# A change to a kernel

A Trainium2 kernel in raw Bass. Each change is traced through the code before it is run; then its result is given, and at the end why.

## The inputs

From the reference program:

~~~python
kernel_name = 'mk_adaln_ffn_d1_seqx_r4_c95fc1'
~~~

The reference program's inputs, by name, type and shape:

~~~text
x: float32 [32, 64, 1024]
itok_B_8_3872: int32 [32]
L0_cond_log_dt: float32 [64]
L0_cond_C: float32 [64, 64, 2]
L0_cond_log_A_real: float32 [64, 64]
L0_cond_A_imag: float32 [64, 64]
L0_cond_D: float32 [64]
L0_ffn_gate_qweight: int32 [128, 2752]
L0_ffn_gate_scales: float16 [8, 2752]
L0_ffn_gate_zeros: int32 [8, 344]
L0_ffn_up_qweight: int32 [128, 2752]
L0_ffn_up_scales: float16 [8, 2752]
L0_ffn_up_zeros: int32 [8, 344]
L0_ffn_down_qweight: int32 [344, 1024]
L0_ffn_down_scales: float16 [22, 1024]
L0_ffn_down_zeros: int32 [22, 128]
~~~

## The kernel

This version passes the check below. Parts that the changes do not touch are left out, as marked.

~~~python
from contextlib import ExitStack
import numpy as np
import concourse.bass as bass
from concourse import mybir
F32 = mybir.dt.float32
F32R = mybir.dt.float32r
F16 = mybir.dt.float16
BF16 = mybir.dt.bfloat16
I32 = mybir.dt.int32
U16 = mybir.dt.uint16
ALU = mybir.AluOpType
ACT = mybir.ActivationFunctionType
P = 128
B, H, L = 32, 64, 1024
NS = 64
HID, INTER, PACK, GROUP = 1024, 2752, 8, 128
KT = L // P
HG = 4
NG = H // HG
HC = 16
NHC = H // HC
TOK = B * H
HALF = TOK // 2
HALF_G = NG // 2
KPAD = P + L
POOL_G = 12
TRING = 8
G = 8
NT = 22
TAIL = NT - 1
M_TAIL = INTER - TAIL * P
TILES = 2 * NT
NH = HID // P
ROWS = G * NT
LAG = 11
QRING = 4
TURN_AT, TURN_STEP = 181, 8
TINY = float(2.0 ** -60)
MAGIC = float(1.5 * 2 ** 23)
TWO_PI = 2 * np.pi
# ... lines 41 to 46 left out
PI_BELOW = float(np.nextafter(np.float32(np.pi), np.float32(0)))
C_B, C_A, C_LCOL = 0, 32, 64
C_OFFR, C_OFFR_T, C_OFFL, C_OFFL_T, C_NHPI = 72, 73, 74, 75, 76
C_N = 80
def const_table():
    t = np.zeros((P, C_N), np.float32)
    t[:, C_B:C_B + 32] = np.arange(32)
    t[:, C_A:C_A + 32] = 32 * np.arange(32)
    t[:, C_LCOL:C_LCOL + KT] = P * np.arange(KT)[None, :] + np.arange(P)[:, None]
    real = np.arange(P) < NS
    t[:, C_OFFR] = np.where(real, np.pi / 2, 0)
    t[:, C_OFFR_T] = np.where(real, 0.25, 0)
    t[:, C_OFFL] = np.where(real, np.pi / 2, np.pi)
    t[:, C_OFFL_T] = np.where(real, 0.25, 0.5)
    t[:, C_NHPI] = -np.pi / 2
    return t
def shift_table():
    return (4 * (np.arange(P) % PACK)).astype(np.int32)[:, None]
class Count:
    def __init__(self, sem):
        self.sem, self.n = sem, 0
    def inc(self, ins):
        ins.then_inc(self.sem, 1)
        self.n += 1
    def value(self):
        return self.n
def is_tail(tau):
    return tau % NT == TAIL
def full_before(tau):
    return tau - tau // NT
def turns_before(n):
    return sum(TURN_AT + TURN_STEP * j < n for j in range(4))
def down_at(tau, hid):
    n = NH * tau + hid
    return n + turns_before(n)
def turn_at(hf, j):
    if hf == 0:
        return TURN_AT + TURN_STEP * j + 1 + j
    return NH * TILES + 4 + j
def load_at(m, tau):
    if m in ("g", "u"):
        return "gu".index(m) if tau == 0 else 2 * tau + full_before(tau) - 1 + "gu".index(m)
    ahead = 0 if tau + 1 == TILES else 1 if is_tail(tau + 1) else 2
    return 2 * tau + full_before(tau + 1) + 1 + ahead
def build_program(nc, x, itok, log_dt, C, log_A, A_imag, D, gq, gs, gz, uq, us, uz, dq, ds, dz,
                  ctab, stab, ident_in, out):
    kpad = nc.dram_tensor("kernel_padded", (H, KPAD), F32, kind="Internal").ap()
    zscr = nc.dram_tensor("zeros_plus_one", (3, ROWS, P), BF16, kind="Internal").ap()
    with ExitStack() as ctx:
        def sb(name, shape, dt=F32):
            return ctx.enter_context(nc.sbuf_tensor(name, shape, dt))
        def sem(name):
            return ctx.enter_context(nc.semaphore(name))
        pair = [ctx.enter_context(nc.psum_tensor(f"pair{i}", [P, 2, 512], F32)) for i in range(4)]
# ... lines 101 to 104 left out
        shifts = sb("shifts", [P, 1], I32)
        ident16 = sb("ident16", [P, P], F16)
        with ExitStack() as over:
            def sbo(name, shape, dt=F32):
                return over.enter_context(nc.sbuf_tensor(name, shape, dt))
# ... lines 110 to 117 left out
            with ExitStack() as early:
                def sbe(name, shape, dt=F32):
                    return early.enter_context(nc.sbuf_tensor(name, shape, dt))
# ... lines 121 to 140 left out
            with ExitStack() as once:
                par_h = once.enter_context(nc.sbuf_tensor("par_h", [H, 4, 2, NS], F32))
# ... lines 143 to 152 left out
        with ExitStack() as half_2:
            y2 = half_2.enter_context(nc.sbuf_tensor("y2", [P, KT, HALF], F32))
# ... lines 155 to 158 left out
        mid_h = sb("mid_h", [P, 2, HALF], F32R)
        mid_l = sb("mid_l", [P, 2, HALF], F32R)
        w = {m: [None, sb(f"w{m}1", [P, G, P], F32R)] for m in ("g", "u")}
        w["d"] = [sb("wd0", [P, HID], F32R), None]
        q_in = [sb(f"q_in{i}", [P, G, P], I32) for i in range(2)]
        w["g"][0], w["u"][0] = sb("wg0", [P, G, P], F32R), sb("wu0", [P, G, P], F32R)
        z_in = [sb(f"z_in{i}", [P, G, P], BF16) for i in range(2)]
# ... lines 166 to 187 left out
        q_loaded = [sem(f"q_loaded{i}") for i in range(QRING)]
        q_shifted, centered = sem("q_shifted"), sem("centered")
        gate_mm, gate_scaled, up_mm, up_scaled = sem("gate_mm"), sem("gate_scaled"), sem("up_mm"), sem("up_scaled")
        mid_done, midh_done, midl_done = sem("mid_done"), sem("midh_done"), sem("midl_done")
        down_mm, down_taken = sem("down_mm"), sem("down_taken")
        x2_cast, x2_split = sem("x2_cast"), sem("x2_split")
        o16_done = [sem("o16_done0"), sem("o16_done1")]
        x_fin_in = [sem(f"x_fin_in{i}") for i in range(8)]
        out_ready, out_stored = sem("out_ready"), [sem(f"out_stored{i}") for i in range(4)]
        gate_ps, down_ps, up_ps = pair[0], [pair[1], pair[2]], pair[3]
        def x_rows(g):
            return bass.AP(x.tensor, g * (HG * L), [[H * L, B], [L, HG], [1, L]])
        def x_slot(hf, tt):
            if hf == 1 and tt >= 4:
                return q_in[tt - 4][:].rearrange("p g n -> p (g n)").bitcast(F32)
            return x_fin[:, tt % 4, :]
        block = ctx.enter_context(nc.Block())
        @block.sync
        def _(sp):
            sp.dma_start(logs[:, 0:1], log_dt.rearrange("(h o) -> h o", o=1)).then_inc(logs_in, 16)
            sp.dma_start(logs[:, 1:1 + NS], log_A).then_inc(logs_in, 16)
            sp.dma_start(len_i[:], bass.AP(itok.tensor, 0, [[1, B], [0, HG], [1, 1]])).then_inc(len_in, 16)
            sp.dma_start(ai_in[:], A_imag).then_inc(par_in, 16)
            sp.dma_start(x_in[:, 0, :], x_rows(0)).then_inc(x_loaded[0], 16)
# ... lines 212 to 214 left out
            sp.dma_start(tab[:], ctab).then_inc(tab_in, 16)
            sp.dma_start(lens_i[:], bass.AP(itok.tensor, 0, [[0, P], [1, B]])).then_inc(lens_in, 16)
            for g in range(1, 4):
                sp.dma_start(x_in[:, g, :], x_rows(g)).then_inc(x_loaded[g], 16)
            for g in range(4, NG):
                if g - 4 < POOL_G:
                    sp.wait_ge(rev_ready, g - 3)
                else:
                    sp.wait_ge(rev_ready_dve, g - 3 - POOL_G)
                sp.dma_start(x_in[:, g % 4, :], x_rows(g)).then_inc(x_loaded[g % 4], 16)
            sp.wait_ge(zero_stored, 16)
            def store_kernels(hc):
                dst = bass.AP(kpad.tensor, hc * (HC * KPAD) + P, [[32, 32], [KPAD, HC], [1, 32]])
                sp.dma_start(dst, k_sb[:]).then_inc(k_stored, 16)
            def load_toeplitz(g):
                for hh in range(HG):
                    slot = HG * (g % 2) + hh
                    if g >= 2:
                        sp.wait_ge(conv_mm, (g - 2) * HG + hh + 1)
                    src = bass.AP(kpad.tensor, (g * HG + hh) * KPAD + 1, [[1, P], [1, L]])
                    sp.dma_start(toep[:, slot, :], src).then_inc(t_loaded[slot], 16)
            def load_rows():
                sp.wait_ge(rows_clear, 2)
                for m, s in ((0, gs), (1, us)):
                    sp.dma_start(s_rows[:, m, 0, :],
                                 bass.AP(s.tensor, 0, [[P, 16], [INTER, G], [1, P]])).then_inc(rows_in, 16)
                    sp.dma_start(s_rows[0:5 * G, m, 1, :],
                                 bass.AP(s.tensor, 16 * P, [[P, 5], [INTER, G], [1, P]])).then_inc(rows_in, 16)
                    sp.dma_start(s_rows[5 * G:6 * G, 0, 1, M_TAIL * m:M_TAIL * m + M_TAIL],
                                 bass.AP(s.tensor, TAIL * P, [[INTER, G], [1, M_TAIL]])).then_inc(rows_in, 16)
                sp.dma_start(s_rows[:, 2, 0, :], bass.AP(ds.tensor, 0, [[P, P], [1, P]])).then_inc(rows_in, 16)
                sp.dma_start(s_rows[0:ROWS - P, 2, 1, :],
                             bass.AP(ds.tensor, P * P, [[P, ROWS - P], [1, P]])).then_inc(rows_in, 16)
                zw, row = P // PACK, INTER // PACK
                for m, z in ((0, gz), (1, uz)):
                    sp.dma_start(z_rows[:, m, 0, :],
                                 bass.AP(z.tensor, 0, [[zw, 16], [row, G], [1, zw]])).then_inc(rows_in, 16)
                    sp.dma_start(z_rows[0:5 * G, m, 1, :],
                                 bass.AP(z.tensor, 16 * zw, [[zw, 5], [row, G], [1, zw]])).then_inc(rows_in, 16)
                    sp.dma_start(z_rows[5 * G:6 * G, 0, 1, zw // 2 * m:zw // 2 * m + zw // 2],
                                 bass.AP(z.tensor, TAIL * zw, [[row, G], [1, zw // 2]])).then_inc(rows_in, 16)
                sp.dma_start(z_rows[:, 2, 0, :], bass.AP(dz.tensor, 0, [[zw, P], [1, zw]])).then_inc(rows_in, 16)
                sp.dma_start(z_rows[0:ROWS - P, 2, 1, :],
                             bass.AP(dz.tensor, P * zw, [[zw, ROWS - P], [1, zw]])).then_inc(rows_in, 16)
            sp.dma_start(shifts[:], stab).then_inc(shifts_in, 16)
            load_rows()
            sp.wait_ge(k_sb_ready, 1)
            store_kernels(0)
            sp.wait_ge(rev_ready, POOL_G)
            sp.wait_ge(rev_ready_dve, NG - POOL_G)
            sp.wait_ge(k_stored, 16)
            load_toeplitz(0)
            sp.wait_ge(u_turned, NG)
            load_toeplitz(1)
            sp.wait_ge(z_ready, 1)
            for part, n in ((0, P), (1, ROWS - P)):
                sp.dma_start(zscr[:, P * part:P * part + n, :].rearrange("m r n -> r m n"),
                             z_one[0:n, :, part, :]).then_inc(z_stored, 16)
            for hc in range(NHC):
                for q in range(4):
                    g = hc * 4 + q
                    if q == 2 and hc < NHC - 1:
                        sp.wait_ge(k_sb_ready, hc + 2)
                        store_kernels(hc + 1)
                        sp.wait_ge(k_stored, hc * 16 + 32)
                    if g + 2 < NG:
                        load_toeplitz(g + 2)
            loads = 0
            def load_weights(m, tau):
                nonlocal loads
                hf, t = divmod(tau, NT)
                slot, n = loads % QRING, P
                if loads >= QRING:
                    sp.wait_ge(centered, loads - QRING + 1)
                loads += 1
                rows = 16 * INTER
                if m == "d":
                    n = M_TAIL if t == TAIL else P
                    sp.dma_start(q_in[slot][0:n].rearrange("p g n -> p (g n)"),
                                 bass.AP(dq.tensor, 16 * t * HID, [[HID, n // PACK], [0, PACK], [1, HID]])
                                 ).then_inc(q_loaded[slot], 16)
                elif t == TAIL:
                    for e, q in ((0, gq), (1, uq)):
                        for g in range(G):
                            sp.dma_start(q_in[slot][:, g, M_TAIL * e:M_TAIL * e + M_TAIL],
                                         bass.AP(q.tensor, P * t + rows * g,
                                                 [[INTER, 16], [0, PACK], [1, M_TAIL]])
                                         ).then_inc(q_loaded[slot], 16)
                else:
                    q = gq if m == "g" else uq
                    for g in range(G):
                        sp.dma_start(q_in[slot][:, g, :],
                                     bass.AP(q.tensor, P * t + rows * g, [[INTER, 16], [0, PACK], [1, P]])
                                     ).then_inc(q_loaded[slot], 16)
                sp.dma_start(z_in[slot][0:n].rearrange("p g n -> p (g n)"),
                             bass.AP(zscr.tensor, ("gud".index(m) * ROWS + G * t) * P, [[0, n], [1, G * P]])
                             ).then_inc(q_loaded[slot], 16)
            def load_x(hf, tt):
                sp.dma_start(x_slot(hf, tt), x_rows(hf * HALF_G + tt)).then_inc(x_fin_in[tt if hf else tt % 4], 16)
            def store_out(hf, tt):
                dst = bass.AP(out.tensor, (hf * HALF_G + tt) * (HG * L), [[H * L, B], [L, HG], [1, L]])
                sp.dma_start(dst, x_slot(hf, tt)).then_inc(out_stored[tt % 4], 16)
            sp.wait_ge(k_mm, NHC)
            sp.wait_ge(z_stored, 32)
            load_weights("g", 0)
            load_weights("u", 0)
            sp.wait_ge(y_ready, 2 * NG)
            sp.wait_ge(x1_split, HALF_G)
            for tau in range(TILES):
                if tau + 1 < TILES:
                    load_weights("g", tau + 1)
                    if not is_tail(tau + 1):
                        load_weights("u", tau + 1)
                load_weights("d", tau)
                if tau == NT + 1:
                    sp.wait_ge(x2_split, KT)
                    for tt in range(4):
                        load_x(0, tt)
                if NT + 3 <= tau < NT + 7:
                    for tt in range(2 * (tau - NT - 3), 2 * (tau - NT - 3) + 2):
                        if tt % 2 == 0:
                            sp.wait_ge(out_ready, tt // 2 + 1)
                        else:
                            sp.wait_ge(down_taken, turn_at(0, tt // 2) + 1)
                        store_out(0, tt)
                        if 2 <= tt < 6:
# ... lines 341 to 344 left out
            for tt in range(4):
                load_x(1, tt)
            sp.wait_ge(centered, loads)
            for tt in range(4, HALF_G):
                load_x(1, tt)
            for tt in range(HALF_G):
                if tt % 2 == 0:
                    sp.wait_ge(out_ready, 4 + tt // 2 + 1)
                else:
                    sp.wait_ge(down_taken, turn_at(1, tt // 2) + 1)
                store_out(1, tt)
# ... lines 356 to 358 left out
        def _(pool):
            pool.iota(iota_l[:], [[1, L]], base=0, channel_multiplier=0,
                      allow_small_or_imprecise_dtypes=True).then_inc(const_ready, 1)
            pool.memset(zero[:], 0.0).then_inc(const_ready, 1)
            pool.memset(s_rows[:], 1.0).then_inc(rows_clear, 1)
            pool.memset(z_rows[:], 0).then_inc(rows_clear, 1)
            pool.wait_ge(const_ready, 2)
            pool.dma_start(kpad[:, 0:P], zero[:]).then_inc(zero_stored, 16)
            pool.wait_ge(mask_ready, 1)
            for g in range(POOL_G):
                pool.wait_ge(x_loaded[g % 4], g // 4 * 16 + 16)
                if g >= 4:
                    pool.wait_ge(u_turned, g - 3)
                pool.tensor_tensor(x_rev[:, g % 4, :].rearrange("p (c l) -> p c l", c=KT)[:, :, ::-1],
                                   x_in[:, g % 4, :].rearrange("p (c l) -> p c l", c=KT),
                                   mask_row[:].rearrange("p (c l) -> p c l", c=KT), ALU.mult
                                   ).then_inc(rev_ready, 1)
            for g in range(HALF_G):
                pool.wait_ge(x1_cast, g + 1)
                here = slice(P * g, P * g + P)
                pool.tensor_tensor(xs[:, 1, :, here], y_nat[:, g % 2], xs[:, 0, :, here].bitcast(F32), ALU.subtract
                                   ).then_inc(x1_split, 1)
            def split_mid(tau):
                n = M_TAIL if is_tail(tau) else P
                pool.wait_ge(mid_done, tau + 1)
                if tau >= 2:
                    pool.wait_ge(down_mm, down_at(tau - 2, NH - 1) + 1)
                whole = sil[0:n].rearrange("p a b -> p (a b)")
                pool.tensor_copy(mid_h[0:n, tau % 2], whole).then_inc(midh_done, 1)
                pool.wait_ge(midh_done, tau + 1)
                pool.tensor_tensor(mid_l[0:n, tau % 2], whole, mid_h[0:n, tau % 2].bitcast(F32), ALU.subtract
                                   ).then_inc(midl_done, 1)
            def split_x2(kt):
                pool.wait_ge(x2_cast, kt + 1)
                pool.tensor_tensor(xs[:, 1, kt, :], y2[:, kt, :], xs[:, 0, kt, :].bitcast(F32), ALU.subtract
                                   ).then_inc(x2_split, 1)
            def cast_out(hid):
                pool.wait_ge(x2_split, KT)
                pool.wait_ge(down_taken, down_at(TAIL, hid) + 1)
                pool.tensor_copy(o16[:, hid, :], acc[:, hid, :]).then_inc(o16_done[0], 1)
            for tau in range(TILES):
                if tau == TAIL:
                    for kt in range(4):
                        split_x2(kt)
                split_mid(tau)
                if tau == TAIL:
                    for kt in range(4, KT):
                        split_x2(kt)
                    for hid in range(3):
                        cast_out(hid)
                if tau == NT:
                    for hid in range(3, NH):
                        cast_out(hid)
        @block.scalar
        def _(act):
            act.wait_ge(f_args, 1)
            act.activation(exp_are[:], are_arg[:], ACT.Exp).then_inc(f_done, 1)
            act.wait_ge(f_args, 2)
            act.activation(sn[:], arg_s[:], ACT.Sin).then_inc(f_done, 1)
            act.wait_ge(f_args, 3)
            act.activation(cs[:], arg_c[:], ACT.Sin).then_inc(f_done, 1)
            def functions_right(hc):
                act.wait_ge(f_args, hc * 5 + 4)
                act.activation(e_r[:], e_r[:], ACT.Exp).then_inc(f_done, 1)
                act.wait_ge(f_args, hc * 5 + 5)
                act.activation(e_l[:], e_l[:], ACT.Exp).then_inc(f_done, 1)
                act.wait_ge(f_args, hc * 5 + 6)
                act.activation(s_r[:], s_r[:], ACT.Sin).then_inc(f_done, 1)
            def functions_left(hc):
                act.wait_ge(f_args, hc * 5 + 7)
                act.activation(p_1[:], p_1[:], ACT.Sin).then_inc(f_done, 1)
                act.wait_ge(f_args, hc * 5 + 8)
                act.activation(p_2[:], p_2[:], ACT.Sin, bias=tab[:, C_NHPI:C_NHPI + 1]).then_inc(f_done, 1)
            def take_turned(g):
                act.wait_ge(u_turned, g + 1)
                for k in range(2):
                    act.copy(u_all[:, g, 4 * k:4 * k + 4, :].rearrange("p c (h b) -> p c h b", h=HG),
                             turn_ps[g % 2][k].rearrange("p (c b h) -> p c h b", c=4, h=HG)).then_inc(u_all_ready, 1)
# ... lines 437 to 444 left out
            for hc in range(NHC):
                for q in range(4):
                    g = hc * 4 + q
                    if hc < NHC - 1 and q == 0:
                        functions_right(hc + 1)
                    if hc < NHC - 1 and q == 1:
                        functions_left(hc + 1)
                    if g < HALF_G:
                        act.wait_ge(y_ready, 2 * g + 2)
                        act.copy(xs[:, 0, :, P * g:P * g + P], y_nat[:, g % 2]).then_inc(x1_cast, 1)
            def scale_gate(tau, g):
                hf, t = divmod(tau, NT)
                for tb in range(2):
                    act.wait_ge(gate_mm, 2 * (G * tau + g) + tb + 1)
                    act.activation(gate_ps[:, tb, :], gate_ps[:, tb, :], ACT.Copy,
                                   scale=ratio[:, 0, G * t + g:G * t + g + 1]).then_inc(gate_scaled, 1)
            def take_gate(tau):
                hf, t = divmod(tau, NT)
                if tau:
                    act.wait_ge(midl_done, tau)
                n, to = (M_TAIL, P - M_TAIL) if t == TAIL else (P, 0)
                for tb in range(2):
                    act.wait_ge(gate_mm, 2 * (G * tau + G - 1) + tb + 1)
                    act.activation(sil[to:to + n, tb, :], gate_ps[0:n, tb, :], ACT.Silu,
                                   scale=ratio[0:n, 0, G * t + G - 1:G * t + G]).then_inc(gate_scaled, 1)
            def scale_up(tau, g):
                hf, t = divmod(tau, NT)
                for tb in range(2):
                    act.wait_ge(up_mm, 2 * (G * full_before(tau) + g) + tb + 1)
                    act.activation(up_ps[:, tb, :], up_ps[:, tb, :], ACT.Copy,
                                   scale=ratio[:, 1, G * t + g:G * t + g + 1]).then_inc(up_scaled, 1)
            for tau in range(TILES):
                for g in range(G):
                    if g < G - 1:
                        scale_gate(tau, g)
                    else:
                        take_gate(tau)
                    if tau == TAIL:
                        act.copy(xs[:, 0, g, :], y2[:, g, :]).then_inc(x2_cast, 1)
                    if g < G - 1 and not is_tail(tau):
                        scale_up(tau, g)
            for hid in range(NH):
                act.wait_ge(down_taken, down_at(TILES - 1, hid) + 1)
                act.copy(o16[:, hid, :], acc[:, hid, :]).then_inc(o16_done[1], 1)
        @block.vector
        def _(dve):
            step = Count(dve_step)
            def do(*steps):
                for ins in steps:
                    step.inc(ins)
                dve.wait_ge(dve_step, step.value())
            def col(i):
                return tab[:, i:i + 1]
# ... lines 498 to 502 left out
            def times(out_, a_, b_):
                return dve.tensor_tensor(out_, a_, b_, ALU.mult)
            def fma(out_, a_, c, b_):
                return dve.scalar_tensor_tensor(out=out_, in0=a_, scalar=c, in1=b_, op0=ALU.mult, op1=ALU.add)
            def series(p, r):
                yield dve.tensor_scalar(p, r, 1 / 5040.0, None, ALU.mult)
                for c in (1 / 720.0, 1 / 120.0, 1 / 24.0, 1 / 6.0, 0.5, 1.0):
                    yield dve.scalar_tensor_tensor(out=p, in0=p, scalar=c, in1=r, op0=ALU.add, op1=ALU.mult)
# ... lines 511 to 561 left out
            do(times(t1[:], cr, zr[:]), times(t2[:], ci, zi[:]), times(t3[:], cr, zi[:]), times(em1[:], ci, zr[:]))
            do(dve.tensor_tensor(t1[:], t1[:], t2[:], ALU.subtract), dve.tensor_tensor(t3[:], t3[:], em1[:], ALU.add))
            for n in range(2):
                dve.tensor_copy(par_h[:, 0, n, :], are[:]).then_inc(par_ready, 1)
# ... lines 566 to 570 left out
            def wide(v, hc):
                return bass.AP(par[:].tensor, hc * HC + v * H, [[4 * H, P], [1, HC], [0, 32]])
            def exponents(c0):
                return bass.AP(tab[:].tensor, c0, [[C_N, P], [0, HC], [1, 32]])
            def arguments(hc):
                if hc:
                    dve.wait_ge(lr_ready, hc)
                    dve.wait_ge(k_mm, hc)
                dve.tensor_tensor(e_r[:], wide(0, hc), exponents(C_B), ALU.mult).then_inc(f_args, 1)
                dve.tensor_tensor(e_l[:], wide(0, hc), exponents(C_A), ALU.mult).then_inc(f_args, 1)
                dve.tensor_tensor(th_r[:], wide(1, hc), exponents(C_B), ALU.mult)
                do(dve.tensor_tensor(th_l[:], wide(1, hc), exponents(C_A), ALU.mult))
            def reduce(arg, th, off, off_t):
                do(dve.tensor_scalar(turns[:], th[:], 1 / TWO_PI, col(off_t), ALU.mult, ALU.add))
                do(dve.tensor_scalar(turns[:], turns[:], MAGIC, MAGIC, ALU.add, ALU.subtract))
                do(fma(arg[:], turns[:], -PI1, th[:]))
                do(fma(arg[:], turns[:], -PI2, arg[:]))
                do(fma(arg[:], turns[:], -PI3, arg[:]))
                do(dve.tensor_scalar(arg[:], arg[:], col(off), PI_BELOW, ALU.add, ALU.min))
            def reduce_right():
                reduce(s_r, th_r, C_OFFR, C_OFFR_T)
                dve.tensor_scalar(s_r[:], s_r[:], -PI_BELOW, None, ALU.max).then_inc(f_args, 1)
            def reduce_left():
                reduce(p_1, th_l, C_OFFL, C_OFFL_T)
                do(dve.tensor_scalar(p_1[:], p_1[:], -PI_BELOW, None, ALU.max))
                do(dve.scalar_tensor_tensor(out=p_2[:], in0=p_1[:], scalar=-1.0, in1=p_1[:], op0=ALU.mult, op1=ALU.max))
                dve.sem_inc(f_args, 2)
            def combine(hc):
                dve.wait_ge(f_done, hc * 5 + 8)
                dve.tensor_tensor(right[:], e_r[:], s_r[:], ALU.mult)
                do(dve.tensor_tensor(p_1[:], p_1[:], wide(2, hc), ALU.mult))
                do(dve.tensor_tensor(p_2[:], p_2[:], wide(3, hc), ALU.mult))
                do(dve.tensor_tensor(p_1[:], p_1[:], p_2[:], ALU.subtract))
                dve.tensor_tensor(left[:], p_1[:], e_l[:], ALU.mult).then_inc(lr_ready, 1)
            def take_kernel(hc):
                dve.wait_ge(k_mm, hc + 1)
                if hc > 0:
                    dve.wait_ge(k_stored, hc * 16)
                do(dve.tensor_copy(k_sb[:], k_ps[0:32, :].rearrange("p (h b) -> p h b", h=HC)))
                d_piece = bass.AP(d_row[:].tensor, hc * HC, [[H, 1], [1, HC], [1, 1]])
                dve.tensor_tensor(k_sb[0:1, :, 0:1], k_sb[0:1, :, 0:1], d_piece, ALU.add).then_inc(k_sb_ready, 1)
            def mask_input(g):
                dve.wait_ge(x_loaded[g % 4], g // 4 * 16 + 16)
                dve.wait_ge(u_turned, g - 3)
                dve.tensor_tensor(x_rev[:, g % 4, :].rearrange("p (c l) -> p c l", c=KT)[:, :, ::-1],
                                  x_in[:, g % 4, :].rearrange("p (c l) -> p c l", c=KT),
                                  mask_row[:].rearrange("p (c l) -> p c l", c=KT), ALU.mult).then_inc(rev_ready_dve, 1)
            def take_conv(g):
                if 2 <= g < HALF_G:
                    dve.wait_ge(x1_split, g - 1)
                for k in range(2):
                    here = 0 if g < HALF_G else P * (g - HALF_G)
                    rows = y_nat[:, g % 2] if g < HALF_G else y2[:]
                    dve.wait_ge(conv_mm, g * HG + 2 * k + 2)
                    dve.tensor_tensor(
                        rows[:, :, here:here + P].rearrange("p c (b h) -> p h c b", h=HG)[:, 2 * k:2 * k + 2],
                        conv_ps[g % 2][k].rearrange("p (h c b) -> p h c b", h=2, c=KT),
                        bass.AP(mask_t[:].tensor, 0, [[KT * B, P], [0, 2], [B, KT], [1, B]]),
                        ALU.mult).then_inc(y_ready, 1)
            def unpack_rows():
                dve.wait_ge(rows_in, 16 * 16)
                words = z_rows[:].bitcast(U16).rearrange("p m a w -> p (m a w)")
                raw = z_one[:].bitcast(U16).rearrange("p m a n -> p (m a n)")
                for a in range(4):
                    ins = dve.tensor_scalar(raw.rearrange("p (w a) -> p w a", a=4)[:, :, a], words, 4 * a, 15,
                                            ALU.logical_shift_right, ALU.bitwise_and)
                do(ins)
                dve.tensor_scalar(z_one[:].rearrange("p m a n -> p (m a n)"), raw, 1.0, None, ALU.add
                                  ).then_inc(z_ready, 1)
                do(dve.tensor_scalar(s_none[:], s_rows[:, 0:2], 0.0, TINY, ALU.is_equal, ALU.mult))
                dve.tensor_copy(s_full[:, 2], s_rows[:, 2]).then_inc(s_ready, 1)
                dve.tensor_tensor(s_full[:, 0:2], s_rows[:, 0:2], s_none[:], ALU.add).then_inc(s_ready, 1)
            def take_scales():
                dve.wait_ge(s_turned, 1)
                do(dve.tensor_copy(s_turn[:, 0:2], s_ps[0].rearrange("p (m r) -> p m r", m=2)[:, :, 0:ROWS]))
                do(dve.tensor_copy(s_turn[:, 2], s_ps[1][:, 0:ROWS]))
                do(dve.reciprocal(s_inv, s_turn[:, 0:2]))
                by_group = [v.rearrange("p m (t g) -> p (m t) g", g=G) for v in (ratio[:], s_turn[:, 0:2], s_inv)]
                do(dve.tensor_tensor(by_group[0][:, :, 0:G - 1], by_group[1][:, :, 0:G - 1], by_group[2][:, :, 1:G],
                                     ALU.mult),
                   dve.tensor_copy(by_group[0][:, :, G - 1:G], by_group[1][:, :, G - 1:G]),
                   dve.tensor_copy(s_down[:], s_turn[:, 2]))
            loads = 0
            def shift_weights(n=P):
                nonlocal loads
                slot = loads % QRING
                slot_loads = loads // QRING
                dve.wait_ge(q_loaded[slot], q_due[slot])
                loads += 1
                dve.tensor_scalar(q_in[slot][0:n], q_in[slot][0:n], shifts[0:n, 0:1], 15,
                                  ALU.logical_shift_right, ALU.bitwise_and).then_inc(q_shifted, 1)
            q_due = [0] * QRING
            def shift(m, tau):
                n = M_TAIL if m == "d" and is_tail(tau) else P
                parts = 2 if m == "d" else 2 * G + 1 if is_tail(tau) else G + 1
                q_due[loads % QRING] += 16 * parts
                shift_weights(n)
            def center(m, tau):
                slot = (loads - 1) % QRING
                n = M_TAIL if m == "d" and is_tail(tau) else P
                if tau >= 2 and m == "g":
                    dve.wait_ge(gate_mm, 2 * G * (tau - 1))
                if tau >= 2 and m == "u":
                    dve.wait_ge(up_mm, 2 * G * full_before(tau - 1))
                if tau >= 2 and m == "d":
                    dve.wait_ge(down_mm, down_at(tau - 2, NH - 1) + 1)
                dve.wait_ge(q_shifted, loads)
                to = w[m][tau % 2][0:n]
                q, z = q_in[slot][0:n], z_in[slot][0:n]
                if m == "d":
                    q, z = q.rearrange("p g n -> p (g n)"), z.rearrange("p g n -> p (g n)")
                dve.tensor_tensor(to, q, z, ALU.subtract).then_inc(centered, 1)
            def multiply(tau):
                hf, t = divmod(tau, NT)
                dve.wait_ge(gate_scaled, 2 * G * (tau + 1))
                if t == TAIL:
                    n0 = P - M_TAIL
                    dve.scalar_tensor_tensor(out=sil[0:M_TAIL], in0=gate_ps[n0:P],
                                             scalar=ratio[n0:P, 0, G * t + G - 1:G * t + G], in1=sil[n0:P],
                                             op0=ALU.mult, op1=ALU.mult).then_inc(mid_done, 1)
                else:
                    dve.wait_ge(up_mm, 2 * G * (full_before(tau) + 1))
                    dve.scalar_tensor_tensor(out=sil[:], in0=up_ps[:], scalar=ratio[:, 1, G * t + G - 1:G * t + G],
                                             in1=sil[:], op0=ALU.mult, op1=ALU.mult).then_inc(mid_done, 1)
            def take_down(tau, hid):
                hf, t = divmod(tau, NT)
                at = down_at(tau, hid)
                ps = down_ps[at % 2][:].rearrange("p a b -> p (a b)")
                scale = s_down[:, NH * t + hid:NH * t + hid + 1]
                dve.wait_ge(down_mm, at + 1)
                if t == 0:
                    if hf == 1:
                        dve.wait_ge(o16_done[0], hid + 1)
                    dve.tensor_scalar(acc[:, hid, :], ps, scale, None, ALU.mult).then_inc(down_taken, 1)
                else:
                    dve.wait_ge(down_taken, down_at(tau - 1, hid) + 1)
                    dve.scalar_tensor_tensor(out=acc[:, hid, :], in0=ps, scalar=scale, in1=acc[:, hid, :],
                                             op0=ALU.mult, op1=ALU.add).then_inc(down_taken, 1)
            def finish(hf, j):
                at = turn_at(hf, j)
                dve.wait_ge(down_mm, at + 1)
                for i in range(2):
                    tt = 2 * j + i
                    dve.wait_ge(x_fin_in[tt if hf else tt % 4], 48 if hf and tt < 4 else 16 if hf else 16 * (tt // 4 + 1))
                    to = x_slot(hf, tt)
                    dve.tensor_tensor(to, down_ps[at % 2][:, i, :].bitcast(F16), to, ALU.add
                                      ).then_inc(out_ready if i == 0 else down_taken, 1)
            arguments(0)
            reduce_right()
# ... lines 720 to 732 left out
            for hc in range(NHC):
                for q in range(4):
                    g = hc * 4 + q
                    last = hc == NHC - 1
                    if q == 0 and not last:
                        arguments(hc + 1)
                        reduce_right()
                    if q == 1 and not last:
                        reduce_left()
                    if q == 2 and not last:
                        take_kernel(hc + 1)
                    if q == 1 and not last:
                        combine(hc + 1)
                    take_conv(g)
                    if g == 3:
                        take_scales()
                    if last and q in (1, 2):
                        m = "gu"[q - 1]
                        if q == 1:
# ... lines 752 to 754 left out
            for tau in range(TILES):
                for g in range(G):
                    if g == 0 and tau:
                        multiply(tau - 1)
                    n = G * tau + g - LAG
                    if n >= 0:
                        take_down(n // NH, n % NH)
                    if TURN_AT <= n < TURN_AT + 4 * TURN_STEP and (n - TURN_AT) % TURN_STEP == 0:
                        finish(0, (n - TURN_AT) // TURN_STEP)
                    if tau + 1 < TILES:
                        if g == 1:
                            shift("g", tau + 1)
                        if g == 2:
                            center("g", tau + 1)
                        if not is_tail(tau + 1):
                            if g == 3:
                                shift("u", tau + 1)
# ... lines 772 to 783 left out
        def _(pe):
            pe.wait_ge(tab_in, 32)
            def turn(g):
                if g < POOL_G:
                    pe.wait_ge(rev_ready, g + 1)
                else:
                    pe.wait_ge(rev_ready_dve, g - POOL_G + 1)
                if g >= 2:
                    pe.wait_ge(u_all_ready, g * 2 - 2)
                for c in range(KT):
                    mm = pe.transpose(turn_ps[g % 2][c // 4][:, P * (c % 4):P * (c % 4) + P],
                                      x_rev[:, g % 4, P * c:P * c + P], ident[:])
                mm.then_inc(u_turned, 1)
            for g in range(4):
                turn(g)
            pe.wait_ge(par_ready, 8)
            for v in range(4):
                mm = pe.transpose(par_ps[:, v * H:(v + 1) * H], par_h[:, v, :, :].rearrange("p n s -> p (n s)"),
                                  ident[0:H, 0:H])
            mm.then_inc(par_turned, 1)
            for g in range(4, POOL_G):
                turn(g)
            def multiply_kernel(hc):
                pe.wait_ge(lr_ready, hc + 1)
                if hc:
                    pe.wait_ge(k_sb_ready, hc)
                for h in range(HC):
                    mm = pe.matmul(k_ps[0:32, 32 * h:32 * h + 32], left[:, h, :], right[:, h, :],
                                   start=True, stop=True)
                mm.then_inc(k_mm, 1)
            def convolve(hc, q):
                g, half_ = hc * 4 + q, q % 2
                for hh in range(HG):
                    if q == 2 and hh == 1 and hc < NHC - 1:
                        multiply_kernel(hc + 1)
                    n = HG * g + hh
                    slot, k = n % TRING, hh // 2
                    pe.wait_ge(t_loaded[slot], 16 * (n // TRING + 1))
                    if hh % 2 == 0 and g >= 2:
                        pe.wait_ge(y_ready, g * 2 + k - 3)
                    base = 256 * (hh % 2)
                    for d in range(KT):
                        mm = pe.matmul(
                            conv_ps[half_][k][:, base + B * d:base + 256],
                            toep[:, slot, P * d:P * d + P],
                            u_all[:, g, 0:KT - d, B * hh:B * hh + B],
                            start=(d == 0), stop=(d == KT - 1))
                    mm.then_inc(conv_mm, 1)
            def turn_scales():
                pe.wait_ge(s_ready, 2)
                for m in range(3):
                    to = s_ps[m // 2][:, 256 * (m % 2):256 * (m % 2) + ROWS]
                    pe.transpose(to[:, 0:P], s_full[:, m, 0, :], ident[:])
                    mm = pe.transpose(to[:, P:ROWS], s_full[0:ROWS - P, m, 1, :], ident[0:ROWS - P, 0:ROWS - P])
                mm.then_inc(s_turned, 1)
            multiply_kernel(0)
            for g in range(POOL_G, NG):
                turn(g)
            pe.wait_ge(u_all_ready, 2 * NG)
            for hc in range(NHC):
                for q in range(4):
                    convolve(hc, q)
                    if hc == 0 and q == 2:
                        turn_scales()
            def gate(tau, g):
                hf, t = divmod(tau, NT)
                if g == 0:
                    pe.wait_ge(centered, load_at("g", tau) + 1)
                    if tau == 0:
                        pe.wait_ge(x1_split, HALF_G)
                    if tau and is_tail(tau - 1):
                        pe.wait_ge(mid_done, tau)
                if tau == NT:
                    pe.wait_ge(x2_split, g + 1)
                for tb in range(2):
                    if G * tau + g:
                        pe.wait_ge(gate_scaled, 2 * (G * tau + g) - 1 + tb)
                    for part in range(2):
                        mm = pe.matmul(gate_ps[:, tb, :], w["g"][tau % 2][:, g, :],
                                       xs[:, part, g, 512 * tb:512 * tb + 512],
                                       start=g == 0 and part == 0, stop=part == 1, skip_group_check=g > 0)
                    mm.then_inc(gate_mm, 1)
            def up(tau, g):
                if g == 0:
                    pe.wait_ge(centered, load_at("u", tau) + 1)
                    if tau:
                        pe.wait_ge(mid_done, tau)
                for tb in range(2):
                    if g:
                        pe.wait_ge(up_scaled, 2 * ((G - 1) * full_before(tau) + g) - 1 + tb)
                    for part in range(2):
                        mm = pe.matmul(up_ps[:, tb, :], w["u"][tau % 2][:, g, :],
                                       xs[:, part, g, 512 * tb:512 * tb + 512],
                                       start=g == 0 and part == 0, stop=part == 1, skip_group_check=g > 0)
                    mm.then_inc(up_mm, 1)
            def down(tau, hid):
                n, at = M_TAIL if is_tail(tau) else P, down_at(tau, hid)
                if hid == 0:
                    pe.wait_ge(centered, load_at("d", tau) + 1)
                    pe.wait_ge(midl_done, tau + 1)
                if at >= 2:
                    pe.wait_ge(down_taken, at - 1)
                for tb in range(2):
                    for part, mid in enumerate((mid_h, mid_l)):
                        mm = pe.matmul(down_ps[at % 2][:, tb, :], w["d"][tau % 2][0:n, P * hid:P * hid + P],
                                       mid[0:n, tau % 2, 512 * tb:512 * tb + 512], start=part == 0, stop=part == 1)
                mm.then_inc(down_mm, 1)
            def turn_out(hf, j):
                at = turn_at(hf, j)
                if j == 0:
                    pe.wait_ge(o16_done[hf], NH)
                    pe.wait_ge(ident16_ready, 1)
                pe.wait_ge(down_taken, at - 1)
                for i in range(2):
                    to = down_ps[at % 2][:, i, :].bitcast(F16)
                    for hid in range(NH):
                        mm = pe.transpose(to[:, P * hid:P * hid + P],
                                          o16[:, hid, P * (2 * j + i):P * (2 * j + i) + P], ident16[:])
                mm.then_inc(down_mm, 1)
            pe.wait_ge(y_ready, 2 * NG)
            for tau in range(TILES):
                for g in range(G):
                    gate(tau, g)
                    n = G * tau + g - LAG
                    if n >= 0:
                        down(n // NH, n % NH)
                    if TURN_AT <= n < TURN_AT + 4 * TURN_STEP and (n - TURN_AT) % TURN_STEP == 0:
                        turn_out(0, (n - TURN_AT) // TURN_STEP)
                    if not is_tail(tau):
                        up(tau, g)
            for n in range(G * TILES - LAG, G * TILES):
                down(n // NH, n % NH)
            for j in range(4):
                turn_out(1, j)
_INS = ["x", "itok_B_8_3872", "L0_cond_log_dt", "L0_cond_C", "L0_cond_log_A_real", "L0_cond_A_imag", "L0_cond_D",
        "L0_ffn_gate_qweight", "L0_ffn_gate_scales", "L0_ffn_gate_zeros",
        "L0_ffn_up_qweight", "L0_ffn_up_scales", "L0_ffn_up_zeros",
        "L0_ffn_down_qweight", "L0_ffn_down_scales", "L0_ffn_down_zeros"]
def kernel(**inputs):
# ... lines 923 to 926 left out
    def give(name, a):
        arrays[name] = a
        args.append(nc.dram_tensor(name, a.shape, mybir.dt.from_np(a.dtype), kind="ExternalInput").ap())
# ... lines 930 to 934 left out
    args.append(nc.dram_tensor("out_0_dram", (B, H, L), F32, kind="ExternalOutput").ap())
# ... lines 936 to 939 left out
~~~

## The check

Each version is built for the chip and then run in the instruction-level simulator with its race detector on. The run must end, and the outputs must be finite and agree with the reference within bounds. A version can fail by a data race, a semaphore race, a deadlock, NaN or inf, wrong values, a read of memory that it has not written, or a refusal by the build. The simulator fills memory that was never written with NaN and refuses most reads of bytes that still belong to an earlier tile.

## Change 1, to the kernel above

~~~diff
--- before.py
+++ after.py
@@ -283,15 +283,19 @@
             def load_weights(m, tau):
                 nonlocal loads
                 hf, t = divmod(tau, NT)
-                slot, n = loads % QRING, P
+                slot = loads % QRING
                 if loads >= QRING:
                     sp.wait_ge(centered, loads - QRING + 1)
                 loads += 1
                 rows = 16 * INTER
-                if m == "d":
-                    n = M_TAIL if t == TAIL else P
-                    sp.dma_start(q_in[slot][0:n].rearrange("p g n -> p (g n)"),
-                                 bass.AP(dq.tensor, 16 * t * HID, [[HID, n // PACK], [0, PACK], [1, HID]])
+                if m == "d" and t == TAIL:
+                    for part in range(2):
+                        sp.dma_start(q_in[slot][M_TAIL * part:M_TAIL * part + M_TAIL].rearrange("p g n -> p (g n)"),
+                                     bass.AP(dq.tensor, 16 * t * HID, [[HID, M_TAIL // PACK], [0, PACK], [1, HID]])
+                                     ).then_inc(q_loaded[slot], 16)
+                elif m == "d":
+                    sp.dma_start(q_in[slot][:].rearrange("p g n -> p (g n)"),
+                                 bass.AP(dq.tensor, 16 * t * HID, [[HID, P // PACK], [0, PACK], [1, HID]])
                                  ).then_inc(q_loaded[slot], 16)
                 elif t == TAIL:
                     for e, q in ((0, gq), (1, uq)):
@@ -306,8 +310,8 @@
                         sp.dma_start(q_in[slot][:, g, :],
                                      bass.AP(q.tensor, P * t + rows * g, [[INTER, 16], [0, PACK], [1, P]])
                                      ).then_inc(q_loaded[slot], 16)
-                sp.dma_start(z_in[slot][0:n].rearrange("p g n -> p (g n)"),
-                             bass.AP(zscr.tensor, ("gud".index(m) * ROWS + G * t) * P, [[0, n], [1, G * P]])
+                sp.dma_start(z_in[slot][:].rearrange("p g n -> p (g n)"),
+                             bass.AP(zscr.tensor, ("gud".index(m) * ROWS + G * t) * P, [[0, P], [1, G * P]])
                              ).then_inc(q_loaded[slot], 16)
             def load_x(hf, tt):
                 sp.dma_start(x_slot(hf, tt), x_rows(hf * HALF_G + tt)).then_inc(x_fin_in[tt if hf else tt % 4], 16)
@@ -386,8 +390,10 @@
                 whole = sil[0:n].rearrange("p a b -> p (a b)")
                 pool.tensor_copy(mid_h[0:n, tau % 2], whole).then_inc(midh_done, 1)
                 pool.wait_ge(midh_done, tau + 1)
-                pool.tensor_tensor(mid_l[0:n, tau % 2], whole, mid_h[0:n, tau % 2].bitcast(F32), ALU.subtract
-                                   ).then_inc(midl_done, 1)
+                low = mid_h[M_TAIL:P, tau % 2] if is_tail(tau) else mid_l[:, tau % 2]
+                pool.tensor_tensor(low, whole, mid_h[0:n, tau % 2].bitcast(F32), ALU.subtract).then_inc(midl_done, 1)
+                if is_tail(tau):
+                    pool.wait_ge(midl_done, tau + 1)
             def split_x2(kt):
                 pool.wait_ge(x2_cast, kt + 1)
                 pool.tensor_tensor(xs[:, 1, kt, :], y2[:, kt, :], xs[:, 0, kt, :].bitcast(F32), ALU.subtract
@@ -651,23 +657,20 @@
                    dve.tensor_copy(by_group[0][:, :, G - 1:G], by_group[1][:, :, G - 1:G]),
                    dve.tensor_copy(s_down[:], s_turn[:, 2]))
             loads = 0
-            def shift_weights(n=P):
+            def shift_weights():
                 nonlocal loads
                 slot = loads % QRING
-                slot_loads = loads // QRING
                 dve.wait_ge(q_loaded[slot], q_due[slot])
                 loads += 1
-                dve.tensor_scalar(q_in[slot][0:n], q_in[slot][0:n], shifts[0:n, 0:1], 15,
+                dve.tensor_scalar(q_in[slot][:], q_in[slot][:], shifts[:, 0:1], 15,
                                   ALU.logical_shift_right, ALU.bitwise_and).then_inc(q_shifted, 1)
             q_due = [0] * QRING
             def shift(m, tau):
-                n = M_TAIL if m == "d" and is_tail(tau) else P
-                parts = 2 if m == "d" else 2 * G + 1 if is_tail(tau) else G + 1
+                parts = (1 if m == "d" else G) * (1 + is_tail(tau)) + 1
                 q_due[loads % QRING] += 16 * parts
-                shift_weights(n)
+                shift_weights()
             def center(m, tau):
                 slot = (loads - 1) % QRING
-                n = M_TAIL if m == "d" and is_tail(tau) else P
                 if tau >= 2 and m == "g":
                     dve.wait_ge(gate_mm, 2 * G * (tau - 1))
                 if tau >= 2 and m == "u":
@@ -675,8 +678,7 @@
                 if tau >= 2 and m == "d":
                     dve.wait_ge(down_mm, down_at(tau - 2, NH - 1) + 1)
                 dve.wait_ge(q_shifted, loads)
-                to = w[m][tau % 2][0:n]
-                q, z = q_in[slot][0:n], z_in[slot][0:n]
+                to, q, z = w[m][tau % 2][:], q_in[slot][:], z_in[slot][:]
                 if m == "d":
                     q, z = q.rearrange("p g n -> p (g n)"), z.rearrange("p g n -> p (g n)")
                 dve.tensor_tensor(to, q, z, ALU.subtract).then_inc(centered, 1)
@@ -877,16 +879,18 @@
                                        start=g == 0 and part == 0, stop=part == 1, skip_group_check=g > 0)
                     mm.then_inc(up_mm, 1)
             def down(tau, hid):
-                n, at = M_TAIL if is_tail(tau) else P, down_at(tau, hid)
+                at = down_at(tau, hid)
                 if hid == 0:
                     pe.wait_ge(centered, load_at("d", tau) + 1)
                     pe.wait_ge(midl_done, tau + 1)
                 if at >= 2:
                     pe.wait_ge(down_taken, at - 1)
+                parts = (mid_h,) if is_tail(tau) else (mid_h, mid_l)
                 for tb in range(2):
-                    for part, mid in enumerate((mid_h, mid_l)):
-                        mm = pe.matmul(down_ps[at % 2][:, tb, :], w["d"][tau % 2][0:n, P * hid:P * hid + P],
-                                       mid[0:n, tau % 2, 512 * tb:512 * tb + 512], start=part == 0, stop=part == 1)
+                    for part, mid in enumerate(parts):
+                        mm = pe.matmul(down_ps[at % 2][:, tb, :], w["d"][tau % 2][:, P * hid:P * hid + P],
+                                       mid[:, tau % 2, 512 * tb:512 * tb + 512],
+                                       start=part == 0, stop=part == len(parts) - 1)
                 mm.then_inc(down_mm, 1)
             def turn_out(hf, j):
                 at = turn_at(hf, j)
~~~

### Trace

1. The diff, hunk by hunk. No judgement yet.
- `load_weights`: the tail "d" load becomes two 64-row DMAs into `q_in[slot]` on `q_loaded[slot]`. The `z_in` load always covers 128 partitions, and `n` disappears.
- `split_mid`: in a tail, the low part goes to `mid_h[M_TAIL:P, tau % 2]` instead of `mid_l`, with an extra Pool wait on `midl_done`.
- `shift_weights`/`shift`: always 128 partitions, with a new formula for `parts`.
- `center`: always 128 partitions of `w`, `q_in` and `z_in`.
- `down`: in a tail, one matmul per bank over 128 rows with `mid_h` alone; otherwise two as before.

2. Constants. TAIL = 21, and M_TAIL = 2752 - 21·128 = 64. Tails are tau = 21 and tau = 43, both with tau % 2 = 1. So P - M_TAIL = 64 = M_TAIL, and `mid_h[M_TAIL:P]` has exactly 64 partitions.

3. Does the doubled "d" load fetch the right rows? Part 0 writes partitions 0..63 and part 1 writes 64..127. Both take `16 * t * HID`, which is packed row 336 = 2688/8, with 8 rows each repeated 8 times, giving 64 rows of 1024 words. Sizes match: destination [64, 1024], source 8·8·1024. Partition 64+p needs the nibble of partition p. `shift_table` gives 4·(p % 8), and 64 is a multiple of 8, so the shifts agree. Packed row 343 is the last of 344, so nothing runs out of bounds. Both halves therefore hold the same 64 weight rows.

4. Are the zeros right in the upper half? The source is row `2 * ROWS + 8 * 21` = 520 of the flattened 528, eight rows of 128, i.e. 1024 values ending at row 527. The `[0, P]` step repeats them on every partition. All 64 tail rows lie in group 21, so every partition needs those same values. This is the shape that full "d" tiles already use.

5. Semaphore counts. Can the wait pass early or hang? SP issues these parts: full "d" 1+1 = 2, tail "d" 2+1 = 3, full "g"/"u" 8+1 = 9, tail "g" 16+1 = 17. The new formula gives (1)(1)+1 = 2, (1)(2)+1 = 3, 8+1 = 9 and 8·2+1 = 17. A tail "u" never occurs (`if not is_tail(tau + 1)`). Since `q_due[slot]` accumulates, a tail "d" now adds 48 on both sides, and all later targets on that slot move equally. Could increments from the slot's next load help meet the wait? SP refills a slot only after `centered` reaches `loads - QRING + 1`. DVE raises that after its `q_loaded` wait for the earlier load, so the full sum always means that all of this load's DMAs landed. The Trainium skill warns about several DMAs on one semaphore only where an intermediate value is trusted, and none is here.

6. Overwriting slots. The upper 64 partitions of `q_in[slot]` and `z_in[slot]` are now written in a tail "d" load. Their previous reader was `center` of four loads before, covered by the same `centered` wait. `shift_weights` then reads 128 partitions, all loaded under step 3. For a tail "g", columns 0..63 and 64..127 are both loaded on all partitions, unchanged. The definitions of slots 2 and 3 are left out; full tiles already use all 128 partitions of each.

7. `center` for tail "d": `to` is `w["d"][1][:]`, [128, 1024], against `q` and `z` rearranged to [128, 1024]. The previous reader is `down(19, ·)`, covered by `dve.wait_ge(down_mm, down_at(tau - 2, NH - 1) + 1)`. `w["d"][1]` is defined in left-out lines, but odd full tiles such as tau = 19 already use its 128 rows. `q_shifted` and `centered` each still rise by one per load, so `load_at` holds. The left-out calls of `shift` and `center` keep their signatures.

8. `split_mid(21)`. Pool waits `mid_done` ≥ 22 and `down_mm` for `down(19, 7)`, whose matmuls were the last readers of `mid_h[:, 1]`. It copies `sil[0:64]` into `mid_h[0:64, 1]` and waits `midh_done` ≥ 22. It then subtracts: inputs `sil[0:64]` and `mid_h[0:64, 1]`, output `mid_h[64:128, 1]`. Shapes are [64, 1024] three times. Do input and output overlap? No: partitions 0..63 against 64..127. Is the write overdue against a reader of the upper half? The same `down_mm` wait covers it, since `down(19)` read all 128 rows.

9. Is that operand legal on Pool? Both inputs start at partition 0, the output at 64, all in SBUF, each stepping one row in dim 0; starts fall on 32-partition boundaries. The output dtype stays F32R as for `mid_l`. The Trainium skill describes each Q7 core as serving its own 16 partitions in ordinary elementwise work and does not say that a shifted output is refused. Its warning, that a Pool instruction reading partitions a different core wrote needs a completion wait, supposes such accesses can occur, and waits stand on both sides: `midh_done` before, `pool.wait_ge(midl_done, tau + 1)` after. A residual doubt remains about the builder.

10. The added wait: can it stall? `midl_done` rises by exactly one per tau from the instruction just before, so at tau = 21 it reaches 22 unaided. The following `split_x2(4..7)` and `cast_out` are only delayed; nothing that the subtract needs comes after them on Pool.

11. `down(21, hid)`. PE waits `centered` and `midl_done` ≥ 22. The subtract follows the completed copy, so that value covers both halves of `mid_h`. Weights are [128, 128], moving is `mid_h[:, 1, 512·tb ..]`, [128, 512], output one bank. `parts` has length 1, so `start` and `stop` are both true and `mm` is assigned. The sum is Σ w·hi over rows 0..63 plus Σ w·lo over 64..127, the value the two old matmuls gave. Integer weights are the same in both halves, so no factor of two appears. For full tiles, `len(parts) - 1` = 1, unchanged.

12. Leftover readers. `mid_l[:, 1]` is not written at tau 21 and not read there; at tau 23 it is fully written before `down(23)`. `mid_h[:, 1]` is rewritten at tau 23 after `down_mm` for `down(21, 7)`, itself after `midl_done` 22. `sil` is rewritten by `take_gate(22)` after `midl_done` ≥ 22, i.e. after both Pool reads. The second tail, tau 43, repeats this behind `down(41, 7)`, and `load_x(1, 4..7)` into `q_in` still follows `centered` ≥ `loads`.

13. Weighing. No count, row, shape or ordering comes out wrong. The riskiest new access is Pool's write to `mid_h[64:128, 1]`: it is ordered against earlier matmuls by the `down_mm` wait and against later ones by `midl_done`, leaving only the operand rule of step 9 slightly open. The version should pass.

Verdict before the run: it passes the check (chance of passing: 88 in 100).

### Result

The version passed the check. It also gave the right result on a Trainium2 chip.

## Why change 1 passed

A near version failed with a data race:

~~~text
RaceCondition: Serialization hazard (Pool instruction with Q7 core 0 writing SBUF partitions 64-79 then Pool instruction with Q7 core 4 writing SBUF partitions 64-79): the earlier instruction is Pool instruction #78 and engine Pool is only synchronized with Pool instructions through #77 when the current instruction issues; two Q7 cores both reading, or both writing, the same 16 SBUF partitions at the same time can corrupt data and hang the Pool engine (seen on trn2 hardware). Make the Pool engine wait for the earlier instruction's completion before it issues the current one.
Earlier instruction:
[cut]
~~~

From that version to this one:

~~~diff
--- before.py
+++ after.py
@@ -393,4 +393,6 @@
                 low = mid_h[M_TAIL:P, tau % 2] if is_tail(tau) else mid_l[:, tau % 2]
                 pool.tensor_tensor(low, whole, mid_h[0:n, tau % 2].bitcast(F32), ALU.subtract).then_inc(midl_done, 1)
+                if is_tail(tau):
+                    pool.wait_ge(midl_done, tau + 1)
             def split_x2(kt):
                 pool.wait_ge(x2_cast, kt + 1)
~~~

The change could most easily have broken at Pool's new subtract in a tail, which takes `whole` from partitions 0 to 63 and writes `low = mid_h[M_TAIL:P, tau % 2]`, partitions 64 to 127. Cores are counted from an operand's start partition, so core 0 writes 64 to 79 there. In an instruction on operands that start at partition 0, core 4 writes those partitions. The Trainium skill's GPSIMD page says that consecutive Pool instructions are not a barrier between cores; the message adds the write-write case as the deciding rule.

The line that keeps it right is `pool.wait_ge(midl_done, tau + 1)` under `if is_tail(tau):`. It makes Pool wait for the subtract's own completion before its next instruction.

The near version differs only by lacking that wait. Its message names "Q7 core 0 writing SBUF partitions 64-79 then Pool instruction with Q7 core 4 writing" the same partitions. The earlier one is the tau 21 subtract: no other Pool output in the printed code is sliced from partition 64, and Pool issues nothing after the tau 43 subtract. The later one is likely the next full-height Pool write, in `split_x2(4)`; the printed part of the message names neither line. Before the subtract, `pool.wait_ge(midh_done, tau + 1)` orders it after the copy. The arithmetic holds because both halves of the tail's weights are the same 64 rows.

The trace in hindsight. The forecast was right. Steps 8, 9 and 10 decided it: step 9 names the waits on both sides of the subtract, `midh_done` before and `pool.wait_ge(midl_done, tau + 1)` after. It rests them on a Pool read of another core's partitions; the near version's message shows a write-write clash of two cores on 64 to 79, which the trace does not name. The counts hold: 2, 3, 9 and 17 parts, row 520 of 528, packed rows 336 to 343. Steps 6 and 7 lean on left-out definitions of slots 2 and 3 and of `w["d"][1]`. The result settles step 9's doubt: the build takes an output that starts at partition 64 with inputs that start at 0, and the chip gave the right result.

To carry over. When a Pool instruction's output starts at another partition than its neighbours' operands, map cores from each operand's start, and check that Pool waits for completion both before and after it.
